# A change to a kernel

A Trainium2 kernel in Tile. Each change is traced through the code before it is run; then its result is given, and at the end why.

## The inputs

The reference program's inputs, by name, type and shape:

~~~text
r_user_embedding: float32 [1024, 128]
r_item_historical_embedding: float32 [1024, 100, 128]
r_item_embedding: float32 [1024, 128]
r_mask: int32 [1024, 100]
r_sequential_length: int32 [1024]
L0_rec_gru_Wih: float32 [384, 128]
L0_rec_gru_Whh: float32 [384, 128]
L0_rec_gru_bih: float32 [384]
L0_rec_gru_bhh: float32 [384]
L0_rec_att_W0: float32 [80, 512]
L0_rec_att_b0: float32 [80]
L0_rec_att_W1: float32 [40, 80]
L0_rec_att_b1: float32 [40]
L0_rec_att_W2: float32 [1, 40]
L0_rec_att_b2: float32 [1]
L0_rec_aug_Wr: float32 [128, 256]
L0_rec_aug_br: float32 [128]
L0_rec_aug_Wu: float32 [128, 256]
L0_rec_aug_bu: float32 [128]
L0_rec_aug_Wh: float32 [128, 256]
L0_rec_aug_bh: float32 [128]
L0_rec_ph_W0: float32 [200, 640]
L0_rec_ph_b0: float32 [200]
L0_rec_ph_W1: float32 [80, 200]
L0_rec_ph_b1: float32 [80]
L0_rec_ph_W2: float32 [1, 80]
L0_rec_ph_b2: float32 [1]
~~~

## The kernel

This version passes the check below. Parts that the changes do not touch are left out, as marked.

~~~python
from contextlib import ExitStack
import concourse.bass as bass
import concourse.tile as tile
from concourse import mybir
from concourse.bass import ts
from concourse.masks import make_identity
from concourse._compat import with_exitstack
F32 = mybir.dt.float32
BF16 = mybir.dt.bfloat16
I32 = mybir.dt.int32
U8 = mybir.dt.uint8
AF = mybir.ActivationFunctionType
ALU = mybir.AluOpType
AX = mybir.AxisListType
PSUM = bass.MemoryType.PSUM
DRAM = bass.MemoryType.DRAM
P = 128
B = 1024
T = 100
HB = 512
NH = B // HB
NG = B // P
GH = HB // P
R = 32
KH = HB // R
NK = B // R
A0, A1 = 80, 40
M0, M1 = 200, 80
MC = 100
QA, QB = (2, 3), (3, 2)
# ... lines 31 to 34 left out
SC = tuple(R * b + A1 - R for b in QB)
# ... lines 36 to 39 left out
ENDS = (*range(8, 81, 8), 86, 90, 93, 96, 98, T)
G = 4
WHOLE = 1
READ = [G] * WHOLE + [2 * G] * ((T - WHOLE * G) // (2 * G))
READ += [T - sum(READ)] * (sum(READ) < T)
FIRST = [sum(READ[:q]) for q in range(len(READ))]
AHEAD = 2
SOON = P // R
GATHER = 70
EIGHTH, LEAST = 8, 44
ONE = 72
LINES = (((0, 2, 38), (16, 8, 41)), ((0, 40, 41),))
ROOM = [
# ... lines 53 to 55 left out
ALIVE = [[min(HB, 2 * -(-r // (2 * EIGHTH))) for r in room] for room in ROOM] + [[HB] * T]
WIDTHS = [[max(LEAST, n) for n in alive] for alive in ALIVE]
LATE_BANKS, SPARE, NEXT_BANKS = (2, 4, 5), 0, (6, 3, 1, 0)
PR = P // NH
BQ = B // (P // R)
HALF_TIME = T // 2
@with_exitstack
def kernel_body(ctx: ExitStack, tc: tile.TileContext, a: dict, out: bass.AP):
    nc = tc.nc
    const = ctx.enter_context(tc.tile_pool(name="const", bufs=1))
    dram = ctx.enter_context(tc.tile_pool(name="dram", bufs=1, space=DRAM))
    keys_d = [
        dram.tile([B, n * P] if q < WHOLE else [NK * P, n * R], F32, name=f"keys_d{q}")
        for q, n in enumerate(READ)
    ]
    mask_d = dram.tile([T, B], BF16, name="mask_d")
    inv_d = dram.tile([B, 2], I32, name="inv_d")
    perm_d = dram.tile([NH, 2, HB], F32, name="perm_d")
    over_d = dram.tile([1, 1], I32, name="over_d")
    att_d = [dram.tile([T, HB], F32, name=f"att_d{i}") for i in range(NH)]
    pooled_d = dram.tile([B, P], F32, name="pooled_d")
    rlen_d = dram.tile([NG, P], F32, name="rlen_d")
    part_d = dram.tile([B, M0], F32, name="part_d")
    early_d = dram.tile([B, 1], F32, name="early_d")
    def load(name, shape, src=None, dt=F32):
        t = const.tile(shape, dt, name=name)
        nc.sync.dma_start(out=t, in_=a[name] if src is None else src)
        return t
    ident = const.tile([P, P], F32, name="ident")
    item = const.tile([P, B], F32, name="item")
    hist = const.tile([P, B], F32, name="hist")
    pooled = const.tile([P, NK, R], F32, name="pooled")
    idx = const.tile([P, GH, NH * 2], I32, name="idx")
    idx_k = const.tile([P, KH, NH], I32, name="idx_k")
    quad = const.tile([P, SOON], F32, name="quad")
    idx_p = const.tile([P, HB // PR], I32, name="idx_p")
    h_all = const.tile([P, NH, HB], F32, name="h_all")
    h3 = [h_all[:, i, :] for i in range(NH)]
    mid = ctx.enter_context(tc.tile_pool(name="mid", bufs=2))
    kx = ctx.enter_context(tc.tile_pool(name="kx", bufs=NH))
    later = {}
    def gather(dst, src, g, i):
        nc.gpsimd.indirect_dma_start(
            out=dst,
            out_offset=None,
            in_=src,
            in_offset=bass.IndirectOffsetOnAxis(ap=idx[:, g, 2 * i : 2 * i + 1], axis=0),
        )
    rows = {}
    def load_rows(q, i, width, tiles):
        n = READ[q]
        if q < WHOLE:
            r = rows[q, i] = tiles.tile([P, GH, n * P], F32, tag="once", name="rows")
# ... lines 109 to 113 left out
        some = [
            tiles.tile([P, KH // parts, n * R], F32, tag=tag, name="rows") for _ in range(parts)
# ... lines 116 to 120 left out
    def load_row(q, i, k):
        some = rows[q, i]
        part, at = divmod(k, KH // len(some))
        r = some[part]
        if later.get("pace") is not None:
            nc.gpsimd.tensor_copy(r[:, at, 0:1], later["pace"])
        nc.gpsimd.indirect_dma_start(
            out=r[:, at, :],
            out_offset=None,
            in_=keys_d[q],
            in_offset=bass.IndirectOffsetOnAxis(ap=idx_k[:, k, i : i + 1], axis=0),
        )
    def all_of(steps):
        for _ in steps:
            pass
    def gru_phase(pools):
        wih = const.tile([P, 3, P], F32, name="wih")
        nc.sync.dma_start(out=wih, in_=a["wih"])
        xp = pools.enter_context(tc.tile_pool(name="xp", bufs=8))
        x_first = xp.tile([P, HB], F32, name="x")
# ... lines 141 to 143 left out
        x_second = xp.tile([P, HB], F32, name="x")
# ... lines 145 to 147 left out
        pre = pools.enter_context(tc.tile_pool(name="pre", bufs=1))
        brz = const.tile([P, 2], F32, name="brz")
        nc.gpsimd.memset(hist, 0.0)
        table = pre.tile([P, 1], F32, name="table")
        nc.scalar.activation(table, hist[:, 0:1], AF.Sigmoid)
        wk, wkq, wq, w12, bm = [], [], [], [], []
        for i in range(NH):
            for l, n in ((wk, "wk"), (wkq, "wkq"), (wq, "wq"), (w12, "w12_")):
                l.append(const.tile([P, P], F32, name=f"{n}{i}"))
                nc.gpsimd.memset(l[i], 0.0)
            bm.append(const.tile([P, 1], F32, name=f"bm{i}"))
            nc.gpsimd.memset(bm[i], 0.0)
        s_bs = []
        for j in range(2 * NH):
            s_bs.append(const.tile([P, HB], F32, name=f"s_b{j}"))
            nc.gpsimd.memset(s_bs[j], 0.0)
        q0 = pre.tile([P, B], F32, name="q0")
        hp = pools.enter_context(tc.tile_pool(name="hp", bufs=5))
        wp = pools.enter_context(tc.tile_pool(name="wp", bufs=2))
        sp = pools.enter_context(tc.tile_pool(name="sp", bufs=2))
        kp = pools.enter_context(tc.tile_pool(name="kp", bufs=3 * NH))
        ps = pools.enter_context(tc.tile_pool(name="ps", bufs=6, space=PSUM))
        pa = pools.enter_context(tc.tile_pool(name="pa", bufs=2, space=PSUM))
        idle = wp.tile([P, HB], F32, tag="kq", name="idle", bufs=2 * NH)
        nc.vector.memset(idle, 0.0)
        for _ in range(2):
            p = pa.tile([P, HB], F32, tag="a", name="pd")
# ... lines 175 to 194 left out
        def item_part():
            for i in range(NH):
                pq = ps.tile([P, HB], F32, tag="g", name="pq")
                nc.tensor.matmul(
                    pq, lhsT=wq[i], rhs=item[:, ts(i, HB)], start=True, stop=True
                )
                nc.scalar.activation(q0[:, ts(i, HB)], pq, AF.Identity, bias=bm[i])
        def load_later():
            once = dict(tag="once")
            mask_ti = mid.tile([T, B], I32, name="mask_ti", **once)
# ... lines 205 to 209 left out
            mask_tb = mid.tile([T, B], BF16, name="mask_tb", **once)
# ... lines 211 to 213 left out
            on = pre.tile([P, NK, T], U8, name="on")
            later["on"] = on
            for i in reversed(range(NH)):
                mask_i = mid.tile([P, KH, T], I32, name="mask_i", **once)
# ... lines 218 to 226 left out
            len_i = pre.tile([P, NG], I32, name="len_i")
            nc.sync.dma_start(out=len_i, in_=a["len_i"].rearrange("(g p) -> p g", p=P))
            step_i = pre.tile([P, T], I32, name="step_i")
            nc.gpsimd.iota(step_i, pattern=[[1, T]], base=0, channel_multiplier=0)
            ids = pre.tile([P, NG, 2], I32, name="ids")
            nc.gpsimd.iota(ids[:, :, 0], pattern=[[P, NG]], base=0, channel_multiplier=1)
            rooms = []
            for j, lines in enumerate(LINES):
                rooms.append(pre.tile([1, T], I32, name=f"room_i{j}"))
# ... lines 236 to 244 left out
            length = pre.tile([P, NG], F32, name="length")
            nc.scalar.copy(length, len_i)
            step = pre.tile([P, T], F32, name="step")
            nc.scalar.copy(step, step_i)
            own = pre.tile([P, NG], F32, name="own")
            nc.scalar.copy(own, ids[:, :, 0])
            room = []
            for j, room_i in enumerate(rooms):
                room.append(pre.tile([1, T], F32, name=f"room{j}"))
                nc.scalar.copy(room[-1], room_i)
            yield
            alive = mid.tile([P, NG, T], F32, name="alive", **once)
# ... lines 257 to 262 left out
            ones = pre.tile([P, 1], F32, name="ones")
            nc.gpsimd.memset(ones, 1.0)
            rlen = pre.tile([P, NG], F32, name="rlen")
            nc.vector.reciprocal(rlen, length)
            nc.sync.dma_start(out=rlen_d.rearrange("g p -> p g"), in_=rlen)
            len_r = mid.tile([P, B], I32, name="len_r", **once)
            nc.sync.dma_start(out=len_r, in_=a["len_i"].partition_broadcast(P))
            yield
            count = ps.tile([1, T], F32, tag="g", name="count")
# ... lines 272 to 275 left out
            over = pre.tile([1, len(LINES)], F32, name="over")
# ... lines 277 to 287 left out
            over_i = pre.tile([1, 1], I32, name="over_i")
# ... lines 289 to 291 left out
            order = mid.tile([P, B], F32, name="order", **once)
            nc.scalar.copy(order, len_r)
            yield
            row = mid.tile([P, B], F32, name="row", **once)
            nc.gpsimd.iota(
                row,
                pattern=[[1, B]],
# ... lines 299 to 303 left out
            nc.vector.scalar_tensor_tensor(
                out=order, in0=order, scalar=float(B), in1=row, op0=ALU.mult, op1=ALU.subtract
            )
            yield
            r3 = pre.tile([P, 1], F32, name="r3")
            quarter = pre.tile([P, 1], F32, name="quarter")
            nc.vector.memset(quarter, 0.0)
            for p in range(R, P, R):
                nc.vector.tensor_scalar(
                    r3, own[:, 0:1], float(p), float(R), ALU.is_ge, ALU.mult
                )
                nc.vector.tensor_add(quarter, quarter, r3)
            low = later["low"] = pre.tile([P, 2], F32, name="low")
            nc.vector.tensor_sub(r3, own[:, 0:1], quarter)
            nc.vector.tensor_scalar_mul(low[:, 0:1], r3, 3.0)
            nc.vector.tensor_scalar_mul(low[:, 1:2], r3, 3.0 * R)
            nc.vector.tensor_scalar_mul(r3, r3, -3.0)
            yield
            for c in range(SOON):
                nc.vector.tensor_scalar(
                    quad[:, c : c + 1], quarter, float(c * R), None, ALU.is_equal
                )
            yield
            place = pre.tile([P, NG], F32, name="place")
            nc.vector.tensor_scalar(
                place, own, float(P // R), r3, ALU.mult, ALU.add
            )
            nc.vector.tensor_copy(ids[:, :, 1], place)
            nc.vector.scalar_tensor_tensor(
                out=own, in0=length, scalar=float(B), in1=own, op0=ALU.mult, op1=ALU.subtract
            )
            yield
            rank = pre.tile([P, NG], F32, name="rank")
            rank_i = pre.tile([P, NG], I32, name="rank_i")
            for g in range(NG):
                above = mid.tile([P, B], F32, name="above", **once)
                nc.vector.tensor_scalar(
# ... lines 341 to 343 left out
                    0.0,
                    ALU.is_gt,
                    ALU.add,
                    accum_out=rank[:, g : g + 1],
# ... lines 348 to 367 left out
            place_i = pre.tile([P, KH, NH, 2], I32, name="place_i")
            len_k = pre.tile([P, NK], I32, name="len_k")
# ... lines 370 to 380 left out
            own_place = pre.tile([P, GH, NH * 2], F32, name="own_place")
            nc.scalar.copy(own_place, idx)
            yield
            parts = pre.tile([P, 2, NH, GH], F32, name="parts")
            for i in range(NH):
                at_id, at_place = (own_place[:, :, 2 * i + j] for j in range(2))
                nc.vector.scalar_tensor_tensor(
# ... lines 388 to 390 left out
                    in1=at_place,
                    op0=ALU.mult,
                    op1=ALU.subtract,
                )
# ... lines 395 to 402 left out
            last = pre.tile([P, NK], F32, name="last")
            nc.scalar.copy(last, len_k)
            column = pre.tile([P, R], F32, name="column")
            nc.vector.tensor_scalar(column, step[:, :R], quarter, None, ALU.add)
            yield
            used_first = later["used_first"] = pre.tile([P, SOON, NK], U8, name="used_first")
            used = later["used"] = []
            for i, dt in enumerate((BF16, U8)):
                ks = ts(i, KH)
                used.append(pre.tile([P, KH, R], dt, name=f"used{i}"))
                nc.vector.tensor_tensor(
                    out=used[i],
                    in0=last[:, ks].unsqueeze(2).to_broadcast([P, KH, R]),
                    in1=column.unsqueeze(1).to_broadcast([P, KH, R]),
                    op=ALU.is_gt,
                )
                nc.vector.tensor_scalar(
                    used_first[:, :, ks].rearrange("p c k -> p k c"),
                    used[i][:, :, :SOON],
                    quad[:, 0:1],
                    None,
                    ALU.mult,
                )
                yield
# ... lines 427 to 443 left out
        class Half:
            def __init__(self, i):
                self.i = i
                self.cols = ts(i, HB)
                self.ks = ts(i, KH)
                self.h = {}
                self.mv = self.copy = None
                self.first = {}
                self.todo = []
                self.x = {0: x_second if i else x_first}
                self.m = {}
                self.kt = {}
                self.s_bs = s_bs[i::NH]
            def load(self, t, again=False):
                if t or again:
                    x = xp.tile([P, HB], F32, name="x")
                    nc.sync.dma_start(out=x, in_=a["hist_x"][t][:, self.cols])
                    self.x[t] = x
            def load_mask(self, t):
                m = xp.tile([P, HB], BF16, name="m")
                nc.sync.dma_start(
                    out=m, in_=mask_d[t, self.cols].partition_broadcast(P)
                )
                self.m[t] = m
            def history(self, t):
                acc = hist[:, self.cols]
                x, m = self.x[t], self.m.pop(t)
                d = wp.tile([P, HB], F32, tag="kw", name="xm")
                nc.gpsimd.tensor_mul(d, x, m)
                nc.gpsimd.tensor_add(acc, acc, d)
            def gru(self, t, after_gate, after_sum):
                x = self.x[t]
                h = self.h[t - 1] if t else hist[:, self.cols]
                hn = hp.tile([P, HB], F32, tag="h", name="hn")
                self.h[t] = hn
                def gate(g, parts):
                    p = ps.tile([P, HB], F32, tag="g", name=f"ps{g}")
                    for j, (w, v) in enumerate(parts):
                        for q in range(P // R):
                            nc.tensor.matmul(
                                p[ts(q, R), :],
                                lhsT=w[:, g, ts(q, R)],
                                rhs=v,
                                start=(j == 0),
                                stop=(j == len(parts) - 1),
                            )
                    return p
                both = ((wih, x), (whh, h)) if t else ((wih, x),)
                pr = gate(0, both)
                r = wp.tile([P, HB], F32, tag="r", name="r")
# ... lines 494 to 499 left out
                u = wp.tile([P, HB], F32, tag="u", name="u")
# ... lines 501 to 515 left out
                d = wp.tile([P, HB], F32, tag="d", name="d")
# ... lines 517 to 522 left out
                kq = wp.tile([P, HB], F32, tag="kq", name="kq", bufs=2 * NH)
                nc.vector.tensor_mul(kq, pi, item[:, self.cols])
                self.first[t] = hn, kq
            def keep(self):
                if self.copy is not None:
                    nc.scalar.copy(*self.copy)
                    self.copy = None
            def transpose(self, t):
                q, n = divmod(t, G)
                h = self.h.pop(t) if t < T - 1 else self.h[t]
                if n == 0:
                    self.kt[q] = (kx if q % 4 == 1 else kp).tile(
# ... lines 535 to 548 left out
            def store(self, q):
                row, part = divmod(q - WHOLE, 2)
                nc.sync.dma_start(
                    out=keys_d[WHOLE + row].rearrange("(k p) m -> p k m", p=P)[
                        :, self.ks, ts(part, G * R)
                    ],
                    in_=self.kt[q].rearrange("p k n c -> p k (n c)"),
                )
            def pool(self, count, eng, cs=slice(0, R)):
                while count and self.todo:
                    e, n, t = self.todo.pop(0)
                    count -= t is not None
                    acc = pooled[:, self.ks, cs]
                    if n is None:
                        eng.tensor_add(acc, acc, e)
                        continue
                    psum = eng is nc.vector and e[1] is not None
                    w = e[psum][:, self.ks, n].unsqueeze(2).to_broadcast(acc.shape)
                    if t is None:
                        eng.tensor_mul(acc, acc, w)
                        continue
                    k = self.kt[t // G][:, :, t % G, cs]
                    if t == 0:
                        eng.tensor_mul(acc, k, w)
                    else:
                        if psum:
                            d = blocked(banks["kw"])[:, :, cs]
                        else:
                            d = wp.tile([P, KH, R], F32, tag="kw", name="kw")[:, :, cs]
                        eng.tensor_mul(d, k, w)
                        eng.tensor_add(acc, acc, d)
                    if t % G == G - 1 and cs.stop == R:
                        del self.kt[t // G]
            def product(self, cs):
                e, n, t = self.todo.pop()
                d = wp.tile([P, KH, R], F32, tag="kw", name="kw")[:, :, cs]
                w = e[1][:, self.ks, n].unsqueeze(2).to_broadcast(d.shape)
                nc.vector.tensor_mul(d, self.kt[t // G][:, :, t % G, cs], w)
                self.todo.append((d, None, t))
            def load_features(self):
                self.rlen = xp.tile([P, HB], F32, tag="x", name="rlen")
                nc.sync.dma_start(
                    out=self.rlen,
                    in_=rlen_d.rearrange("g p -> (g p)")[self.cols].partition_broadcast(P),
                )
                self.user = xp.tile([P, HB], F32, tag="x", name="user")
                nc.sync.dma_start(out=self.user, in_=a["user"][:, self.cols])
            def cross_features(self):
                acc = hist[:, self.cols]
                nc.gpsimd.tensor_mul(acc, acc, self.rlen)
                self.cross = xp.tile([P, HB], F32, tag="x", name="cross")
                nc.gpsimd.tensor_mul(self.cross, item[:, self.cols], acc)
            def features(self, g):
                if g == 0:
                    self.part = kp.tile([P, GH, M0], F32, tag="kt", name="part")
                b = slice(self.i * HB + g * P, self.i * HB + (g + 1) * P)
                comb = (
                    self.user[:, ts(g, P)], item[:, b], hist[:, b], self.cross[:, ts(g, P)]
                )
                p = banks["f"][g % 2][:, :M0]
                for c, v in enumerate(comb):
                    nc.tensor.matmul(
                        p,
                        lhsT=v,
                        rhs=later["m0"][:, c, :],
                        start=(c == 0),
                        stop=(c == len(comb) - 1),
                    )
                yield
                nc.scalar.copy(self.part[:, g, :], p)
                if g == GH - 1:
                    nc.sync.dma_start(
                        out=part_d[self.cols, :].rearrange("(g p) f -> p g f", p=P),
                        in_=self.part,
                    )
                yield
        def blocked(t):
            return t.rearrange("p (k r) -> p k r", r=R)
        halves = [Half(i) for i in range(NH)]
        left = {}
        banks = {}
        def attend(t):
            p = left[t] = [pa.tile([P, HB], F32, tag="a", name="pm") for _ in halves]
            old = [half.mv if t else hist[:, half.cols] for half in halves]
            k_rows = slice(0 if t <= T else 2 * R, P)
            def pack(i, q, w, v, start, stop):
                s = ts(q, R)
                nc.tensor.matmul(p[i][s, :], lhsT=w[:, s], rhs=v, start=start, stop=stop)
            def first(i, q, j):
                if t < T:
                    w = (wk, wkq)[j][i]
                    pack(i, q, w, halves[i].first[t][j], j == 0 and q != QB[i], j == 1)
            def more(i, q):
                pack(i, q, w12[i][k_rows, :], old[i][k_rows, :], True, q == QA[i] or t >= T)
            def query(i, *groups):
                for q in groups:
                    pack(i, q, wq[i], item[:, halves[i].cols], False, False)
            for turn in range(2 * NH):
                i, j = divmod(turn, 2)
                if j and T - 2 <= t < T:
                    query(i, 0, 1)
                    if i:
                        query(1, QB[1])
                        query(0, QB[0])
                for q in range(2):
                    first(i, q, j)
                if i == 0:
                    for q in range(2, P // R):
                        more((QA, QB)[j].index(q), q)
                else:
                    for q in range(2, P // R):
                        first(QB.index(q), q, j)
        blocks = [0, *ENDS]
        soft = {"stages": [], "exp": None, "j": 0}
        def take(t):
            if t < 0:
                return
            p = left.pop(t)
            rows = slice(0 if t < T else 2 * R, P)
            sums = []
            for half in halves:
                if t < T - 2:
                    sums.append(wp.tile([P, HB], F32, name="f"))
                    nc.vector.tensor_add(sums[-1], p[half.i], q0[:, half.cols])
            for half in halves:
                half.mv = wp.tile([P, HB], F32, name="mv", bufs=4)
                to, of, bias = half.mv[rows, :], p[half.i][rows, :], bm[half.i][rows, :]
                if t < T - 2:
                    nc.scalar.activation(to, sums[half.i], AF.Relu)
                else:
                    nc.scalar.activation(to, of, AF.Relu, bias=bias)
            s, j = t - 2, soft["j"]
            if s < 0:
                return
            for half in halves:
                nc.sync.dma_start(
                    out=s_bs[NH * (j % 2) + half.i].rearrange("(p r) f -> p r f", r=R)[
                        :, s - blocks[j], :
                    ],
                    in_=half.mv[SC[half.i] : SC[half.i] + 1, :]
                    .unsqueeze(1)
                    .to_broadcast([1, P // R, HB]),
                )
            if s == blocks[j + 1] - 1:
                softmax()
        def softmax():
# ... lines 695 to 700 left out
            e = sp.tile([P, NK, 2 * G + 1], F32, name="e", bufs=3)
# ... lines 702 to 707 left out
            top = sp.tile([P, NK], F32, name="top", bufs=3)
            den = sp.tile([P, NK], F32, name="den", bufs=3)
# ... lines 710 to 712 left out
            def scores(i):
                ks = ts(i, KH)
                if banks:
                    pt = blocked(banks["pt"])
                else:
                    pt = pa.tile([P, KH, R], F32, tag="a", name="pt")
                nc.vector.transpose(
                    pt, s_bs[NH * (j % 2) + i].rearrange("p (k r) -> p k r", r=R)
                )
                nc.vector.tensor_mul(e[:, ks, :n], pt[:, :, :n], on[:, ks, :])
            def tops():
                scores(1)
                nc.vector.tensor_reduce(top_n, e[:, :, :n], AX.X, ALU.max)
                if j:
                    nc.vector.tensor_max(top, top_n, top_old)
                    nc.vector.tensor_sub(e[:, :, n], top_old, top_n)
                    if both[1] is not None:
                        nc.vector.tensor_scalar_min(e[:, :, n], e[:, :, n], 0.0)
                nc.vector.tensor_sub(
                    e[:, :, :n], e[:, :, :n], top.unsqueeze(2).to_broadcast([P, NK, n])
                )
                soft["exp"] = exponents
            def exponents():
                nc.scalar.activation(e[:, :, :rows], e[:, :, :rows], AF.Exp)
            def sums():
# ... lines 738 to 745 left out
                if j:
                    if old is None:
                        old = sp.tile([P, NK], F32, name="old")
# ... lines 749 to 764 left out
        def stage(count=1):
            for _ in range(count):
                if soft["stages"]:
                    soft["stages"].pop(0)()
        def exponents():
            if soft["exp"] is not None:
                soft["exp"]()
                soft["exp"] = None
        def nothing():
            pass
        rest = load_later()
        early = [load_rows(0, i, HB, mid) for i in range(NH)]
        more_early = load_rows(1, 0, HB, kx)
        def gather_early(n):
            for _ in range(n):
                next(more_early)
        late, again, early_from = 6, 24, 84
        for s in range(T):
# ... lines 783 to 786 left out
            def loads():
# ... lines 788 to 793 left out
                if s == T - AHEAD:
                    for half in halves:
                        block = later["block", half.i] = xp.tile([P, HB], F32, tag="x", name="block")
# ... lines 797 to 809 left out
            def after_gate():
                halves[1].keep()
                if s:
                    take(s - 2)
                loads()
            staged = None
            for half in halves:
# ... lines 817 to 821 left out
                if half.i == 0:
                    staged = bool(soft["stages"])
                    stage(0 if last else 1)
            exponents()
            if s == 0:
                attention_weights()
            else:
                if not staged:
                    next(rest, None)
                if s == 1:
                    item_part()
                attend(s - 1)
            for n_x in range(s + (s > early_from), min(s + (s >= early_from), T - 1) + 1):
                for half in halves:
                    if n_x >= late:
                        half.history(n_x)
            for half in halves:
                if last:
                    half.cross_features()
            if s == T - 2:
                gather_early(4)
            for half in halves:
                half.pool(2 if len(half.todo) > 7 or s >= 92 else 1, nc.gpsimd)
                if s >= GATHER:
                    next(early[half.i], None)
            if more_history and due == 2:
                halves[i].history(n)
        all_of(rest)
        low = later["low"]
        for half in halves:
            block = later["block", half.i]
            nc.vector.tensor_scalar(block, block, low[:, 1:2], None, ALU.is_equal)
        nc.vector.tensor_scalar(q0, q0, low[:, 0:1], None, ALU.is_equal)
        b = [ps.tile([P, HB], F32, tag="g", name="last") for _ in range(6)]
        banks.update(e=[b[0], b[5]], kw=b[4], pt=b[3], f=[b[1], b[2]])
        features = [half.features(g) for half in halves for g in range(GH)]
        def some(*these):
            for f in these:
                next(features[f])
        gather_early(4)
        some(0, 1)
        take(T - 2)
# ... lines 864 to 869 left out
        take(T - 1)
        some(2)
        attend(T)
        some(3)
        for half in halves:
# ... lines 875 to 877 left out
        for half in halves:
            half.todo = [
                ((w[0], copy if w[0] is weights else None), n, t) for w, n, t in half.todo
            ]
        halves[0].pool(T, nc.gpsimd)
        halves[1].pool(2, nc.vector)
        stage()
        take(T)
# ... lines 886 to 892 left out
        def key(n, half):
            k = later["key", n, half.i] = (h3[half.i], hist[:, half.cols])[n]
            p = pa.tile([P, HB], F32, tag="a", name="pk")
            for g in range(GH):
                nc.tensor.transpose(
                    p[:, ts(g, P)], rows[0, half.i][:, g, ts(n, P)], ident
                )
            nc.scalar.copy(k, p)
        for half in halves:
            key(0, half)
        some(6, 7)
        halves[1].pool(1, nc.vector)
        stage()
        halves[0].pool(T, nc.gpsimd)
        gather_early(2)
        soon, rest = slice(0, SOON), slice(SOON, R)
        late = [[], list(halves[1].todo)]
        halves[1].pool(T, nc.vector, soon)
        some(6, 7)
        stage(2)
        exponents()
        for half in halves:
            key(1, half)
        halves[1].store((T - 1) // G)
        for half in halves:
            gates = (item[:, half.cols], s_bs[NH * ((soft["j"] - 1) % 2) + half.i])
            later["gates", half.i] = gates
            for to, (n, f) in zip(gates, (("u", AF.Sigmoid), ("h", AF.Tanh))):
                if half.i:
                    p = banks["f"].pop(0)
                else:
                    p = pa.tile([P, HB], F32, tag="a", name=f"p{n}")
# ... lines 925 to 930 left out
                )
                nc.scalar.activation(to, p, f, bias=later["b" + n])
        stage()
        for half in halves:
# ... lines 935 to 938 left out
        w = wp.tile([P, HB], F32, tag="d", name="first_w")[:, : SOON * NK]
        nc.vector.tensor_mul(
            w.rearrange("p (c k) -> p k c", c=SOON),
            pooled[:, :, soon],
            later["used_first"].rearrange("p c k -> p k c"),
        )
        halves[1].todo = late[1]
        halves[1].pool(1, nc.vector, rest)
        chosen = []
        for half in halves:
            p = pa.tile([P, HB], F32, tag="a", name="by_row")
            nc.tensor.matmul(p, lhsT=w, rhs=q0[:, half.cols], start=True, stop=True)
            chosen.append(s_bs[NH * (soft["j"] % 2) + half.i])
            nc.vector.tensor_mul(chosen[-1], p, later["block", half.i])
            later["chosen", half.i] = chosen[-1]
        for half in halves:
            p = pa.tile([P, HB], F32, tag="a", name="first")
            nc.tensor.matmul(
                p,
                lhsT=quad[:, 0:1].to_broadcast([P, P]),
                rhs=chosen[half.i],
                start=True,
# ... lines 961 to 965 left out
        halves[0].todo = late[0]
        q = (T - 1) // G
        kept = halves[0].kt[q]
        for half, eng in zip(halves, (nc.gpsimd, nc.vector)):
            half.pool(T, eng, rest)
            acc = pooled[:, half.ks, :]
            eng.tensor_mul(acc, acc, later["used"][half.i])
        for half in reversed(halves):
            to = pooled_d[half.cols, :].rearrange("(k r) f -> r k f", r=R)
            for p in range(P // R):
                nc.sync.dma_start(
                    out=to[:, :, ts(p, R)], in_=pooled[ts(p, R), half.ks, :]
                )
        halves[0].kt[q] = kept
        halves[0].store(q)
        all_of(more_early)
    def augru_phase(pools, widths, alive):
        qp = pools.enter_context(tc.tile_pool(name="qp3", bufs=4 * NH))
        wp = pools.enter_context(tc.tile_pool(name="wp3", bufs=3))
        sp = pools.enter_context(tc.tile_pool(name="sp3", bufs=2))
        kp = pools.enter_context(tc.tile_pool(name="kp3", bufs=4))
        minus = [wp.tile([P, P], F32, name=f"minus{j}", bufs=1) for j in range(2)]
        one = min((t for t in range(T) if widths[t] <= ONE), default=T)
        sums = {}
        ps = [
            pools.enter_context(tc.tile_pool(name=f"ps3_{n}", bufs=1, space=PSUM))
            for n in range(7)
        ]
        pa = pools.enter_context(tc.tile_pool(name="pa3", bufs=1, space=PSUM))
        wr, wu, wh = later["wr"], later["wu"], later["wh"]
        keys, att, opened, resets, states = {}, {}, {}, {}, {}
        later["pace"] = None
        ring = [*NEXT_BANKS, LATE_BANKS[0], LATE_BANKS[2], LATE_BANKS[1]]
        def bank(name, n=None):
            if n is None:
                n = ring.pop(0)
                ring.append(n)
            return ps[n].tile([P, HB], F32, tag="g", name=name)
        def gather_weights(i):
            r = wp.tile([P, GH, P], F32, tag="att_r", name="att_r", bufs=2)
            for g in range(GH):
                gather(r[:, g, :], pooled_d, g, i)
            return r
        def chosen_rows(i, p, lhsT):
            nc.tensor.matmul(p, lhsT=lhsT, rhs=chosen[i], start=True, stop=True)
        def first_weights(i):
            p = pa.tile([P, HB], F32, tag="a", name="row")
            chosen_rows(i, p, quad[:, 1:2].to_broadcast([P, P]))
            at = att[1, i] = wp.tile([P, HB], F32, name="at", bufs=6)
            nc.scalar.copy(at, p)
        def store_chosen(i, p):
            chosen_rows(i, p[:SOON, :], quad)
            rows_t = wp.tile([P, HB], F32, tag="att_t", name="att_t", bufs=2)
            nc.scalar.copy(rows_t[:SOON, :], p[:SOON, :])
            nc.sync.dma_start(out=att_d[i][:SOON], in_=rows_t[:SOON, :])
            load_att(2, i)
        def store_weights(i):
            n = T - SOON
            p = pa.tile([P, HB], F32, tag="a", name="pw")
            for g in range(GH):
                nc.tensor.transpose(p[:n, ts(g, P)], sorted_rows[i][:, g, SOON:T], ident)
            rows_t = wp.tile([P, HB], F32, tag="att_t", name="att_t", bufs=2)
            nc.vector.tensor_copy(rows_t[:n, :], p[:n, :])
            nc.sync.dma_start(out=att_d[i][SOON:], in_=rows_t[:n, :])
            load_att(SOON, i)
        def load_att(t, i):
            w = widths[t]
            if t >= one and i:
                at = att.pop((t, 0))
            else:
                at = wp.tile([P, HB], F32, name="at", bufs=6)
            att[t, i] = at
            if t >= one:
                at = at[:, ts(i, P)]
            nc.sync.dma_start(
                out=at[:, :w], in_=att_d[i][t, :w].partition_broadcast(P)
            )
        def load_key(t, i):
            q = max(j for j, first in enumerate(FIRST) if first <= t)
            w, m, r = widths[t], t - FIRST[q], rows[q, i]
            if t >= one and i:
                k = keys.pop((t, 0))
            else:
                k = qp.tile([P, HB], F32, name="k3")
            keys[t, i] = k
            if t >= one:
                k = k[:, ts(i, P)]
            if q < WHOLE:
                p = pa.tile([P, HB], F32, tag="a", name="pk3")
                for g in range(-(-w // P)):
                    nc.tensor.transpose(p[:, ts(g, P)], r[:, g, ts(m, P)], ident)
                nc.scalar.copy(k[:, :w], p[:, :w])
            else:
                w, n = -(-w // R), KH // len(r)
                for j, part in enumerate(r):
                    u = min(w - j * n, n)
                    if u > 0:
                        nc.vector.transpose(
                            k.rearrange("p (k r) -> p k r", r=R)[:, j * n : j * n + u, :],
                            part[:, :u, ts(m, R)],
                        )
        def open_gates(t, i, names=("pr", "ph", "pu"), banks=(None,) * 3):
            k = keys[t, i][:, : widths[t]]
            for name, n in zip(names, banks):
                m = {"pr": wr, "ph": wh, "pu": wu}[name]
                p = opened[t, i, name] = bank(name, n)[:, : widths[t]]
                nc.tensor.matmul(p, lhsT=m[:, 1, :], rhs=k, start=True, stop=False)
        def close_gate(t, i, name, m, v):
            p = opened.pop((t, i, name))
            nc.tensor.matmul(p, lhsT=m[:, 0, :], rhs=v, start=False, stop=True)
            return p
        def open_state(t, i):
            r, u, rest = resets.pop((t, i))
            ph = close_gate(t, i, "ph", wh, r)
            c = wp.tile([P, HB], F32, name="c3")[:, : widths[t]]
            nc.scalar.activation(c, ph, AF.Tanh, bias=later["bh"])
            states[i] = u, c, rest, h3[i][:, : widths[t]]
        def half_step(t, i):
            w, h = widths[t], h3[i][:, : widths[t]]
            before, after = ((t - 1, 1), (t, 1)) if i == 0 else ((t, 0), (t + 1, 0))
            if before in resets:
                open_state(*before)
            pr = close_gate(t, i, "pr", wr, h)
            pu = close_gate(t, i, "pu", wu, h)
            if (t, i) == (1, 0):
                first_weights(0)
                open_gates(1, 0, ("ph",), LATE_BANKS[2:])
            nc.scalar.activation(pr, pr, AF.Sigmoid, bias=later["br"])
            nc.scalar.activation(pu, pu, AF.Sigmoid, bias=later["bu"])
            state = states.pop(1 - i, None)
            if state is not None:
                nc.vector.tensor_mul(state[0], state[0], state[1])
            r = wp.tile([P, HB], F32, name="r3")[:, :w]
            nc.vector.tensor_mul(r, h, pr)
            if state is not None:
                nc.vector.tensor_sub(state[3], state[0], state[2])
            if (t, i) == (1, 1):
                first_weights(1)
            nc.vector.tensor_mul(pu, pu, att.pop((t, i))[:, :w])
            rest = wp.tile([P, HB], F32, name="rest")[:, :w]
            nc.vector.scalar_tensor_tensor(
                out=rest, in0=pu, scalar=1.0, in1=h, op0=ALU.subtract, op1=ALU.mult
            )
            later["pace"] = rest[:, 0:1]
            resets[t, i] = r, pu, rest
            if t == 1:
                load_key(2, i)
            if (t, i) == (FIRST[1], 0):
                load_key(t, 1)
            if after[0] < min(T, one) and (*after, "pr") not in opened:
                open_gates(*after)
            elif after[0] == one < T:
                open_both(one, "pr", "pu", "ph")
            if (t, i) == (1, 0):
                store_chosen(0, bank("spare", SPARE))
                store_chosen(1, pa.tile([P, HB], F32, tag="a", name="spare"))
            elif t == 1:
                load_key(3, 0)
            elif t == 2 and i == 0:
                load_key(3, 1)
            elif t == FIRST[1] - 1:
                store_weights(i)
            if t + 2 < T and t != SOON - 2:
                load_att(t + 2, i)
            if (t, i) == (FIRST[1] - 1, 0):
                load_key(t + 1, i)
            if (t, i) == (FIRST[1], 1):
                load_key(t + 1, i)
            if FIRST[1] - 2 < t < T - 2 and (t, i) != (FIRST[1] - 1, 1):
                load_key(t + 2, i)
        def both(tile, w, step=None):
            step = step or w
            return tile[:, : NH * step].rearrange("p (i w) -> p i w", i=NH)[:, :, :w]
        def open_both(t, *names):
            w = widths[t]
            for name in names:
                p = opened[t, name] = bank(name)
                m = {"pr": wr, "ph": wh, "pu": wu}[name]
                nc.tensor.matmul(
                    both(p, w), lhsT=m[:, 1, :], rhs=both(keys[t, 1], w, P),
                    start=True, stop=False,
                )
        def add_both(t, name, m, v, stop):
            w = widths[t]
            nc.tensor.matmul(
                both(opened[t, name], w), lhsT=m, rhs=v[:, :, :w], start=False, stop=stop
            )
        def whole_step(t):
            w = widths[t]
            h = h_all[:, :, :w]
            last = sums.pop(t - 1, None)
            if last is None:
                add_both(t, "pr", wr[:, 0, :], h, True)
                add_both(t, "pu", wu[:, 0, :], h, True)
# ... lines 1160 to 1171 left out
            tile = wp.tile([P, HB], F32, name="r3")
# ... lines 1173 to 1176 left out
            rest = both(wp.tile([P, HB], F32, name="rest"), w)
# ... lines 1178 to 1181 left out
            c = both(wp.tile([P, HB], F32, name="c3"), w)
# ... lines 1183 to 1195 left out
        def last_state(i):
            u, c, rest, h = states.pop(i)
            nc.vector.tensor_mul(u, u, c)
            nc.vector.tensor_sub(h, u, rest)
        def predict(g, last=False):
# ... lines 1201 to 1203 left out
            def of_pool(name):
                return bank(name) if last else pa.tile([P, HB], F32, tag="a", name=name)
            def rows_of(out_ap, in_ap, o, i):
                nc.gpsimd.indirect_dma_start(
                    out=out_ap,
                    out_offset=o and bass.IndirectOffsetOnAxis(ap=idx_p[:, g : g + 1], axis=0),
                    in_=in_ap,
                    in_offset=i and bass.IndirectOffsetOnAxis(ap=idx_p[:, g : g + 1], axis=0),
                )
            part = sp.tile([P, M0], F32, tag=f"part_{tag}", name="part3")
            rows_of(part, part_d, None, True)
            yield
            f0 = sp.tile([MC, n, P], F32, name="f0")
# ... lines 1217 to 1231 left out
            else:
                state = sp.tile([P, NH, PR], F32, name="state3")
# ... lines 1234 to 1262 left out
            f1 = sp.tile([M1, P], F32, name="f1")
# ... lines 1264 to 1268 left out
            y = sp.tile([P, 1], F32, name="y")
# ... lines 1270 to 1288 left out
        def last_places():
            own = sp.tile([P, 1], F32, name="own3", bufs=1)
            nc.gpsimd.tensor_copy(own, idx_p[:, 0:1])
            later["places"] = []
            for i in range(NH):
                row = wp.tile([P, HB], F32, tag="att_r", name="places", bufs=2)
# ... lines 1295 to 1303 left out
        def earlier_results():
            later["all_y"] = wp.tile([P, BQ], F32, tag="att_t", name="all_y", bufs=2)
            nc.sync.dma_start(
                out=later["all_y"],
                in_=early_d.rearrange("(q c) o -> q (o c)", c=BQ)
                .unsqueeze(1)
                .to_broadcast([P // R, R, BQ]),
            )
        def gathers(q):
            for i in range(NH):
                yield from load_rows(q, i, widths[FIRST[q]], kp)
        def spread(q):
            ahead = 3 if widths[FIRST[q]] > HB // 2 else 4
            n = NH * -(-widths[FIRST[q]] // R)
            return spread_over(n, NH * (FIRST[q] - FIRST[q - 1] + 1 - ahead))
        def spread_over(n, slots):
            done = [-(-j * n // slots) for j in range(slots + 1)]
            return [b - a for a, b in zip(done, done[1:])]
# ... lines 1322 to 1375 left out
    def augru(n):
        with ExitStack() as pools, tc.manual_schedule():
            augru_phase(pools, WIDTHS[n], ALIVE[n])
# ... lines 1379 to 1387 left out
    def blocks(w, k):
        return w.reshape(w.shape[0], k, -1).transpose(2, 1, 0)
    def gates(w):
        return w.reshape(3, P, P).transpose(2, 0, 1)
# ... lines 1392 to 1423 left out
def kernel(**inputs):
# ... lines 1425 to 1432 left out
    for name, v in laid.items():
        arrays[f"in_{name}"] = v
        args[name] = nc.dram_tensor(
            f"in_{name}", v.shape, _mybir.dt.from_np(v.dtype), kind="ExternalInput"
        ).ap()
    out = nc.dram_tensor("out_0", (B,), F32, kind="ExternalOutput").ap()
# ... lines 1439 to 1443 left out
~~~

## The check

Each version is built for the chip and then run in the instruction-level simulator with its race detector on. The run must end, and the outputs must be finite and agree with the reference within bounds. A version can fail by a data race, a semaphore race, a deadlock, NaN or inf, wrong values, a read of memory that it has not written, or a refusal by the build. The simulator fills memory that was never written with NaN and refuses most reads of bytes that still belong to an earlier tile. Tile gives a tile its slot at its first write; tiles of one tag take their slots in the order in which the code first writes them, while other ready work may be reordered; a deadlock over slots is found when the kernel is built. The race detector takes semaphore waits and drains, with what follows from them, as order. Queue order serves between TensorE's matmuls and transposes, except in the row-tile case below; on another engine it does not order a compute instruction's write after an earlier compute instruction's read, whatever the distance. It also counts as data races, when nothing orders them, two engines on one PSUM bank and 32-partition quadrant, reads included; two matmuls from different row tiles of one tiling mode into one bank and quadrant; and two Pool instructions in which different Q7 cores both read or both write the same 16 partitions, the cores being counted from each operand's start partition. A wait on an engine's compute instruction covers its earlier compute instructions. Most reads of SBUF or PSUM bytes last written under another tensor's name are refused, padding included.

## Change 1, to the kernel above

~~~diff
--- before.py
+++ after.py
@@ -315,8 +315,8 @@
                 nc.vector.tensor_add(quarter, quarter, r3)
             low = later["low"] = pre.tile([P, 2], F32, name="low")
             nc.vector.tensor_sub(r3, own[:, 0:1], quarter)
-            nc.vector.tensor_scalar_mul(low[:, 0:1], r3, 3.0)
-            nc.vector.tensor_scalar_mul(low[:, 1:2], r3, 3.0 * R)
+            nc.vector.tensor_scalar_mul(low[:, 0:1], r3, -3.0)
+            nc.vector.tensor_scalar_mul(low[:, 1:2], r3, -3.0 * R)
             nc.vector.tensor_scalar_mul(r3, r3, -3.0)
             yield
             for c in range(SOON):
@@ -406,24 +406,18 @@
             nc.vector.tensor_scalar(column, step[:, :R], quarter, None, ALU.add)
             yield
             used_first = later["used_first"] = pre.tile([P, SOON, NK], U8, name="used_first")
-            used = later["used"] = []
-            for i, dt in enumerate((BF16, U8)):
-                ks = ts(i, KH)
-                used.append(pre.tile([P, KH, R], dt, name=f"used{i}"))
-                nc.vector.tensor_tensor(
-                    out=used[i],
-                    in0=last[:, ks].unsqueeze(2).to_broadcast([P, KH, R]),
-                    in1=column.unsqueeze(1).to_broadcast([P, KH, R]),
-                    op=ALU.is_gt,
-                )
-                nc.vector.tensor_scalar(
-                    used_first[:, :, ks].rearrange("p c k -> p k c"),
-                    used[i][:, :, :SOON],
-                    quad[:, 0:1],
-                    None,
-                    ALU.mult,
-                )
-                yield
+            used = later["used"] = pre.tile([P, NK, R], U8, name="used")
+            nc.vector.tensor_tensor(
+                out=used,
+                in0=last.unsqueeze(2).to_broadcast([P, NK, R]),
+                in1=column.unsqueeze(1).to_broadcast([P, NK, R]),
+                op=ALU.is_gt,
+            )
+            yield
+            nc.vector.tensor_scalar(
+                used_first.rearrange("p c k -> p k c"), used[:, :, :SOON], quad[:, 0:1], None, ALU.mult
+            )
+            yield
             for n, shape in (
                 ("wr", [P, 2, P]),
                 ("wu", [P, 2, P]),
@@ -848,10 +842,11 @@
                 halves[i].history(n)
         all_of(rest)
         low = later["low"]
+        def where_equal(t, bias):
+            nc.scalar.activation(t, t, AF.Square, bias=bias)
+            nc.scalar.activation(t, t, AF.Relu, bias=1.0, scale=-1.0)
         for half in halves:
-            block = later["block", half.i]
-            nc.vector.tensor_scalar(block, block, low[:, 1:2], None, ALU.is_equal)
-        nc.vector.tensor_scalar(q0, q0, low[:, 0:1], None, ALU.is_equal)
+            where_equal(later["block", half.i], low[:, 1:2])
         b = [ps.tile([P, HB], F32, tag="g", name="last") for _ in range(6)]
         banks.update(e=[b[0], b[5]], kw=b[4], pt=b[3], f=[b[1], b[2]])
         features = [half.features(g) for half in halves for g in range(GH)]
@@ -867,8 +862,10 @@
         exponents()
         some(0, 1)
         some(2)
+        where_equal(q0[:, ts(0, HB)], low[:, 0:1])
         take(T - 1)
         some(2)
+        where_equal(q0[:, ts(1, HB)], low[:, 0:1])
         attend(T)
         some(3)
         for half in halves:
@@ -904,7 +901,6 @@
         halves[1].pool(1, nc.vector)
         stage()
         halves[0].pool(T, nc.gpsimd)
-        gather_early(2)
         soon, rest = slice(0, SOON), slice(SOON, R)
         late = [[], list(halves[1].todo)]
         halves[1].pool(T, nc.vector, soon)
@@ -966,11 +962,10 @@
         halves[0].todo = late[0]
         q = (T - 1) // G
         kept = halves[0].kt[q]
-        for half, eng in zip(halves, (nc.gpsimd, nc.vector)):
-            half.pool(T, eng, rest)
+        for half in reversed(halves):
+            half.pool(T, nc.vector, rest)
             acc = pooled[:, half.ks, :]
-            eng.tensor_mul(acc, acc, later["used"][half.i])
-        for half in reversed(halves):
+            nc.vector.tensor_mul(acc, acc, later["used"][:, half.ks, :])
             to = pooled_d[half.cols, :].rearrange("(k r) f -> r k f", r=R)
             for p in range(P // R):
                 nc.sync.dma_start(
@@ -1087,9 +1082,9 @@
                 open_state(*before)
             pr = close_gate(t, i, "pr", wr, h)
             pu = close_gate(t, i, "pu", wu, h)
-            if (t, i) == (1, 0):
-                first_weights(0)
-                open_gates(1, 0, ("ph",), LATE_BANKS[2:])
+            if t == 1:
+                first_weights(i)
+                open_gates(1, i, ("ph",), (None, LATE_BANKS[2])[1 - i :])
             nc.scalar.activation(pr, pr, AF.Sigmoid, bias=later["br"])
             nc.scalar.activation(pu, pu, AF.Sigmoid, bias=later["bu"])
             state = states.pop(1 - i, None)
@@ -1100,7 +1095,8 @@
             if state is not None:
                 nc.vector.tensor_sub(state[3], state[0], state[2])
             if (t, i) == (1, 1):
-                first_weights(1)
+                store_chosen(0, bank("spare", SPARE))
+                store_chosen(1, pa.tile([P, HB], F32, tag="a", name="spare"))
             nc.vector.tensor_mul(pu, pu, att.pop((t, i))[:, :w])
             rest = wp.tile([P, HB], F32, name="rest")[:, :w]
             nc.vector.scalar_tensor_tensor(
@@ -1112,19 +1108,20 @@
                 load_key(2, i)
             if (t, i) == (FIRST[1], 0):
                 load_key(t, 1)
-            if after[0] < min(T, one) and (*after, "pr") not in opened:
+            if (t, i) == (1, 0):
+                open_gates(1, 1, ("pr", "pu"))
+            elif after[0] < min(T, one) and (*after, "pr") not in opened:
                 open_gates(*after)
             elif after[0] == one < T:
                 open_both(one, "pr", "pu", "ph")
-            if (t, i) == (1, 0):
-                store_chosen(0, bank("spare", SPARE))
-                store_chosen(1, pa.tile([P, HB], F32, tag="a", name="spare"))
-            elif t == 1:
+            if (t, i) == (1, 1):
                 load_key(3, 0)
-            elif t == 2 and i == 0:
+            elif (t, i) == (2, 0):
                 load_key(3, 1)
-            elif t == FIRST[1] - 1:
-                store_weights(i)
+            elif (t, i) == (2, 1):
+                store_weights(0)
+            elif (t, i) == (3, 0):
+                store_weights(1)
             if t + 2 < T and t != SOON - 2:
                 load_att(t + 2, i)
             if (t, i) == (FIRST[1] - 1, 0):
~~~

### Trace

1. The hunks, in order.
 a. `low` columns change sign: `-3.0` and `-3.0 * R`.
 b. `used` becomes one U8 tile `[P, NK, R]` in `pre`, and `used_first` is formed in one instruction. There are two yields, as before.
 c. `where_equal` on ScalarE (Square, then Relu) replaces `is_equal` on the two `block` tiles.
 d. The same function is applied to the halves of `q0`, around `take(T - 1)`.
 e. One `gather_early(2)` goes away.
 f. The final pooling of both halves is on VectorE, in reversed order, with the stores in the same loop.
 g. `half_step` at t = 1: `first_weights(i)` and the opening of `ph` now run for both halves.
 h. Both `store_chosen` calls move from the end of (1, 0) to the middle of (1, 1).
 i. (1, 0) opens only `pr` and `pu` of (1, 1). `load_key(3, ...)` keeps its trips. `store_weights` moves to (2, 1) and (3, 0).

2. Hunks a, c, d. For partition p, `r3` is p minus `quarter`, that is p mod 32. Square gives (v − 3·r3)², then Relu gives relu(1 − x). For integer v this is 1 at equality and 0 at any distance of at least 1. For p = 37, r3 = 5 and the bias is −15, so v = 15 gives 1 and v = 16 gives 0. For `block` the bias is −480. The fill of `block` and `q0` is in left-out lines of `loads`. The old `is_equal` against integer-valued targets fits this use. The Trainium skill's "ScalarE: Activation LUTs" page gives func(scale·in + bias) with either immediates or [P,1] pointers, so the operands have a legal form. Square and Relu are in the one-ulp group. `low` is complete before either read, because `all_of(rest)` precedes them.

3. Does moving the rewrite of `q0` break a reader? `take` adds `q0` only `if t < T - 2`, so its last reader is `take(97)` at s = 99, before `all_of(rest)`. The first new reader is the matmul `rhs=q0[:, half.cols]` in `by_row`, after both halves are rewritten. This closes.

4. Hunk b. `last` is [P, 32] and `column` is [P, 32], both broadcast to [128, 32, 32]. The U8 output takes 1024 bytes per partition, against 1024 + 512 before, so space shrinks. `used_first` viewed as p k c is [128, 32, 4], equal to `used[:, :, :SOON]`. Every byte is written. This closes.

5. Hunk e. `all_of(more_early)` at the end of the phase issues whatever is left. Those rows come from `keys_d[1]` (t = 4 to 11), stored long before, and go into kx tiles. The left-out lines of `load_rows` hold the choice of tag for the allocations. Nothing printed reads `rows[1, 0]` before the phase ends.

6. Hunk f. Half 1 runs first, then half 0. With `eng is nc.vector`, half 0 now takes `psum` True where `e[1]` is set, so it uses `blocked(banks["kw"])`. VectorE may read and write PSUM in fp32, and only one of the two tensor inputs is in PSUM in each instruction: `w` in the multiply, `d` in the add. `kept = halves[0].kt[q]` is taken before the pool call that deletes it, and it is restored for `store(q)`. `late[0]` is filled in left-out lines. Each `pooled` half is multiplied by `used` before its four stores. No fault appears.

7. Banks at t = 1 (hunks g, i). `ring` starts as 6, 3, 1, 0, 2, 5, 4, assuming the left-out opening lines use explicit banks for step 1. At (1, 0), `(None, LATE_BANKS[2])[1:]` is (5,), so `ph` is in bank 5 as before. Then `pr` and `pu` of (1, 1) take 6 and 3. At (1, 1), `(None, 5)[0:]` zipped with one name gives None, so `ph` takes 1. The ring is then 0, 2, 5, 4, 6, 3, 1, the same as before.

8. Does bank 3 come back too soon? It now holds `pu` of (1, 1). Opening (2, 0) takes 0, 2, 5. Opening (2, 1) at the end of (2, 0) takes 4, 6, 3. Inside (2, 0), `open_state(1, 1)` runs and `tensor_mul(state[0], ...)` and `tensor_sub(state[3], ...)` make the last reads of bank 3. They are written before the opening, so there is no slot cycle. Bank 0, the spare, is copied out in (1, 1) before (2, 0) opens on it. This closes.

9. The attention rows. Who writes `att_d[i]` before each `load_att`? The printed writers are `store_chosen(i)`, rows 0 to 3, and `store_weights(i)`, rows 4 to 99. Run (1, 0) in the new code: `first_weights(0)`, `open_gates`, the sigmoids, `r`, `pu`, `rest`, `load_key(2, 0)`, opening (1, 1), and then the line
 `if t + 2 < T and t != SOON - 2: load_att(t + 2, i)`.
 With t = 1, SOON = 4 and SOON − 2 = 2, the condition holds, so `load_att(3, 0)` is issued. It reads `att_d[0][3, :w]`.

10. Was row 3 of `att_d[0]` written by then? Before the change both `store_chosen` calls stood above that line in the same trip (1, 0), so yes. Now they are under `if (t, i) == (1, 1)`, the next trip. No other printed line writes `att_d[0][:SOON]`. `augru_phase` runs under `tc.manual_schedule()`, and in any case a dependency tracker cannot make a read wait for a write traced after it; the later store would instead be ordered behind the read. So the DMA reads a DRAM row that nothing has written. Lines 1322 to 1375 are left out, but the passing version has no need of an extra writer there and the diff adds none.

11. Does (1, 1) have the same fault? There `store_chosen` comes before `load_att(3, 1)`, so half 1 is sound. `load_att(2, 0)` and `load_att(2, 1)` follow their own stores. Only (3, 0) is early, and its tile is consumed at (3, 0) by `att.pop((t, i))` in the multiply of `pu`, so the bad row would reach the state.

12. Moved `store_weights`: (2, 1) stores rows 4 up of half 0 and loads row 4. (3, 0) stores half 1, then `load_att(5, 0)` reads rows already stored. (3, 1) loads (5, 1) after its store. These are ordered; t = 2 is skipped by `t != SOON - 2`.

13. Weighing. The read in step 10 occurs on every schedule and in every width variant, early in the second phase. It is a read of unwritten DRAM. If the read itself were let through, the result would be reported as NaN. A refusal of the read as never written comes first. The remaining hunks look sound. The forecast is a failure by reading memory never written.

Verdict before the run: it reads memory that it has not written, or goes out of bounds (chance of passing: 5 in 100).

### Result

The version produced NaN or inf.

~~~text
NonfiniteError: att_d0_77 has 64000 nan elements, 100%
~~~

## Trying a fix

Steps 9 and 10 found this fault. `att_d0` is `att_d[0]`, and 64000 is 128 partitions times 500 columns: the broadcast read of row 3 by `load_att(3, 0)`, if `widths[3]` is 500, which likely rests on left-out lines. A repair must place that load after `store_chosen(0, ...)`.

~~~diff
--- before.py
+++ after.py
@@ -1123,5 +1123,7 @@
             elif (t, i) == (3, 0):
                 store_weights(1)
-            if t + 2 < T and t != SOON - 2:
+            if (t, i) == (1, 1):
+                load_att(3, 0)
+            if t + 2 < T and t != SOON - 2 and (t, i) != (1, 0):
                 load_att(t + 2, i)
             if (t, i) == (FIRST[1] - 1, 0):
~~~

Trip (1, 0) no longer loads row 3. Trip (1, 1) loads it for half 0 after both stores, then for half 1, so each read follows its writer. The first six `at` tiles are those of steps 1, 2 and 3, which fit `bufs=6`; the seventh, for (4, 0), reuses the slot of (1, 0), already consumed. The NaN may have hidden a race in the moved pooling or bank openings, whose left-out neighbours cannot be checked. A pass is likely. Chance of passing: 83 in 100.

The patched version passed the check.

The run confirms that the order of store and load was what failed the check; the patched version was not run on a chip. The patch cures the fault: row 3 of half 0 is now read after its store. It gives up part of the prefetch, since that load is issued one trip later. Loading row 3 inside `store_chosen`, in place of the two loads of that row in `half_step`, would also put each read after its store. The width of 500 was marked likely, as `ROOM` is left out. No run tested the other hunks alone.

## Why change 1 failed

A load of a scratch row has to stand in the code after the store of that row: a tracker that follows the code can only order a later store behind the earlier read. The rule comes from the check, which counts unwritten memory as a fault, and from the order of the code. Before the change, both stores stood above the load in the same trip. By the code, a chip would load old DRAM contents as attention for step 3 of half 0 and compute wrong states; not run.

The trace in hindsight. The cause was found, but the predicted form of failure was wrong. Steps 9 and 10 decided it and hold. Step 13 is false in "A refusal of the read as never written comes first": the check reported NaN elements in `att_d[0]` instead. The bank recount in steps 7 and 8 holds, given the explicit banks that step 7 assumes for the left-out opening lines. Steps 2, 5, 6 and 7 leaned partly on left-out lines; the patched version keeps those edits and passed, which supports them in the simulator only. No second fault showed.

To carry over. When a store to a DRAM scratch row is moved to a later trip of an unrolled loop, list every load of that row with its trip, prefetches such as `t + 2` included, and confirm each is still written in code after the store. Under this checker, an unwritten DRAM row surfaced as NaN.
